# A change to a kernel

A Trainium2 kernel in Tile. Each change is traced through the code before it is run; then its result is given, and at the end why.

## The inputs

The reference program's inputs, by name, type and shape:

~~~text
x: float32 [8, 512, 256]
ctx_1024: float32 [8, 64, 256]
mask_Bx1x1xS2_ff0: float32 [8, 1, 1, 64]
L0_xattn_wq: float32 [256, 256]
L0_xattn_bq: float32 [256]
L0_xattn_wk: float32 [256, 256]
L0_xattn_bk: float32 [256]
L0_xattn_wv: float32 [256, 256]
L0_xattn_bv: float32 [256]
L0_xattn_wo: float32 [256, 256]
L0_xattn_bo: float32 [256]
L0_ffn_w_router: float32 [256]
L0_ffn_w_block: float32 [256, 256]
L1_xattn_Wq: float32 [256, 256]
L1_xattn_bq: float32 [256]
L1_xattn_Wk: float32 [256, 256]
L1_xattn_bk: float32 [256]
L1_xattn_Wv: float32 [256, 256]
L1_xattn_bv: float32 [256]
L1_xattn_Wo: float32 [256, 256]
L1_xattn_bo: float32 [256]
L1_ffn_gate_w: float32 [8, 256]
L1_ffn_gate_up_proj: float32 [8, 2048, 256]
L1_ffn_down_proj: float32 [8, 256, 1024]
~~~

## The kernel

This version passes the check below.

~~~python
from contextlib import ExitStack
import concourse.bass as bass
import concourse.tile as tile
from concourse import mybir
from concourse.masks import make_identity
from concourse._compat import with_exitstack
F32 = mybir.dt.float32
AF = mybir.ActivationFunctionType
ALU = mybir.AluOpType
AX = mybir.AxisListType
PSUM = bass.MemoryType.PSUM
P = 128
B = 8
S = 512
SK = 64
D = 256
H = 16
DK = 16
NC = D // P
HC = H // NC
TB = S // P
NT = B * TB
KEEP = 384
E = 8
TOPK = 2
FF = 1024
NF = FF // P
EPS = 1e-5
VW = 2 * (DK + 1)
@with_exitstack
def xattn_ffn_kernel(ctx: ExitStack, tc: tile.TileContext, a: dict, out: bass.AP):
    nc = tc.nc
    keep = ctx.enter_context(tc.tile_pool(name="keep", bufs=1))
    x_sb = keep.tile([P, NT, D], F32, name="x_sb")
    xnT4 = keep.tile([P, NC, NT * P], F32, name="xnT4")
    comb = keep.tile([P, NT, E], F32, name="comb")
    wpool = ctx.enter_context(tc.tile_pool(name="wpool", bufs=1))
    x_t = a["x"].rearrange("b (t p) d -> b p t d", p=P)
    def load_expert(pool, e):
        wgu = pool.tile([P, NC, 2 * FF], F32, tag="wgu", name=f"wgu_{e}")
        wdn = pool.tile([P, NF, D], F32, tag="wdn", name=f"wdn_{e}")
        for c in range(NC):
            nc.sync.dma_start(wgu[:, c, :], a["guT"][e, c * P : (c + 1) * P, :])
        nc.sync.dma_start(wdn, a["dnT"][e].rearrange("(f p) d -> p f d", p=P))
        return wgu, wdn
    with ExitStack() as front:
        const = front.enter_context(tc.tile_pool(name="const", bufs=1))
        work = front.enter_context(tc.tile_pool(name="work", bufs=2))
        small = front.enter_context(tc.tile_pool(name="small", bufs=4))
        ps_m = front.enter_context(tc.tile_pool(name="ps_m", bufs=3, space=PSUM))
        ps_s = front.enter_context(tc.tile_pool(name="ps_s", bufs=2, space=PSUM))
        ps_t = front.enter_context(tc.tile_pool(name="ps_t", bufs=3, space=PSUM))
        def load_mat(name):
            w = const.tile([P, NC, D], F32, name=f"w_{name}")
            nc.gpsimd.dma_start(w, a[name].rearrange("(c p) o -> p c o", p=P))
            return w
        def load_col(name):
            v = const.tile([P, NC], F32, name=f"c_{name}")
            nc.gpsimd.dma_start(v, a[name])
            return v
        def load_row(name):
            v = const.tile([P, D], F32, name=f"r_{name}")
            nc.gpsimd.dma_start(v, a[name].partition_broadcast(P))
            return v
        ctxT = const.tile([P, NC, B, 2, SK], F32, name="ctxT")
        nc.sync.dma_start(x_sb[:, 0:TB, :], x_t[0])
        for r in range(2):
            for c in range(NC):
                nc.sync.dma_start(
                    ctxT[:, c, :, r, :],
                    a["ctxT"][c * P : (c + 1) * P, :].rearrange("p (b k) -> p b k", b=B),
                )
        layers = []
        for l in range(2):
            layers.append(
                {
                    **{n: load_mat(f"{n}{l}") for n in ("wk", "wv", "wq", "wo")},
                    **{n: load_col(f"{n}{l}") for n in ("bk", "bq")},
                    **{n: load_row(f"{n}{l}") for n in ("bv", "bo")},
                }
            )
        for b in range(1, B):
            nc.sync.dma_start(x_sb[:, b * TB : (b + 1) * TB, :], x_t[b])
        w_block = load_mat("w_block")
        w_router = load_col("w_router")
        gwT = const.tile([P, NC, E], F32, name="gwT")
        nc.gpsimd.dma_start(gwT, a["gwT"].rearrange("(c p) e -> p c e", p=P))
        maskb = const.tile([P, B, SK], F32, name="maskb")
        nc.gpsimd.dma_start(
            maskb.rearrange("p b k -> p (b k)"), a["mask"].partition_broadcast(P)
        )
        first_expert = load_expert(wpool, 0)
        ident = const.tile([P, P], F32, name="ident")
        make_identity(nc, ident)
        headm = const.tile([P, HC], F32, name="headm")
        nc.gpsimd.memset(headm, 1.0)
        nc.gpsimd.affine_select(
            out=headm, in_=headm, compare_op=ALU.is_ge, fill=0.0,
            base=0, pattern=[[-DK, HC]], channel_multiplier=1,
        )
        nc.gpsimd.affine_select(
            out=headm, in_=headm, compare_op=ALU.is_ge, fill=0.0,
            base=DK - 1, pattern=[[DK, HC]], channel_multiplier=-1,
        )
        before = const.tile([P, S], F32, name="before")
        nc.gpsimd.memset(before, 1.0)
        nc.gpsimd.affine_select(
            out=before, in_=before, compare_op=ALU.is_gt, fill=0.0,
            base=S - P, pattern=[[-1, S]], channel_multiplier=1,
        )
        lower = const.tile([P, E, E], F32, name="lower")
        nc.gpsimd.memset(lower, 1.0)
        nc.gpsimd.affine_select(
            out=lower, in_=lower, compare_op=ALU.is_gt, fill=0.0,
            base=0, pattern=[[1, E], [-1, E]], channel_multiplier=0,
        )
        mhalf = const.tile([P, TB], F32, name="mhalf")
        nc.gpsimd.memset(mhalf, -0.5)
        wr_b = const.tile([P, NC, P], F32, name="wr_b")
        for c in range(NC):
            nc.vector.tensor_copy(wr_b[:, c, :], w_router[:, c : c + 1].to_broadcast([P, P]))
        nc.vector.tensor_scalar_mul(maskb, maskb, -1000000000.0)
        def keys_values(l, w):
            nc.vector.tensor_scalar_mul(w["bq"], w["bq"], 0.25)
            kT = const.tile([P, NC, B, SK], F32, name=f"kT_{l}")
            for c in range(NC):
                ps = ps_m.tile([P, B, SK], F32, tag="m", name=f"ps_k_{l}_{c}")
                for k in range(NC):
                    nc.tensor.matmul(
                        ps,
                        lhsT=w["wk"][:, k, c * P : (c + 1) * P],
                        rhs=ctxT[:, k, :, 0, :],
                        start=(k == 0),
                        stop=(k == NC - 1),
                    )
                nc.vector.tensor_scalar_add(kT[:, c], ps, w["bk"][:, c : c + 1])
            vbd = const.tile([P, B, H // 2, VW], F32, name=f"vbd_{l}")
            nc.gpsimd.memset(vbd, 0.0)
            for r in range(2):
                o = r * (DK + 1)
                nc.gpsimd.memset(vbd[r * SK : (r + 1) * SK, :, :, o + DK : o + DK + 1], 1.0)
            bv = w["bv"].rearrange("p (j r d) -> p j r d", r=2, d=DK)
            for b in range(B):
                ps = ps_m.tile([P, H // 2, 2, DK], F32, tag="m", name=f"ps_v_{l}_{b}")
                for k in range(NC):
                    nc.tensor.matmul(
                        ps.rearrange("p j r d -> p (j r d)"),
                        lhsT=ctxT[:, k, b, :, :].rearrange("p r k -> p (r k)"),
                        rhs=w["wv"][:, k, :],
                        start=(k == 0),
                        stop=(k == NC - 1),
                    )
                for r in range(2):
                    rows, o = slice(r * SK, (r + 1) * SK), r * (DK + 1)
                    nc.vector.tensor_tensor(
                        vbd[rows, b, :, o : o + DK], ps[rows, :, r, :], bv[rows, :, r, :], ALU.add
                    )
            w["kT"], w["vbd"] = kT, vbd
        def layernorm(b, ph):
            mv = small.tile([P, TB, nc.vector.BN_AGGR_DIM], F32, tag="mv", name=f"mv_{ph}_{b}")
            for t in range(TB):
                st = small.tile([P, nc.vector.BN_STATS_DIM], F32, tag="st", name=f"st_{ph}_{b}_{t}")
                nc.vector.bn_stats(st, x_sb[:, b * TB + t, :])
                nc.vector.bn_aggr(mv[:, t, :], st)
            ve = small.tile([P, TB], F32, tag="ve", name=f"ve_{ph}_{b}")
            nc.vector.tensor_scalar_add(ve, mv[:, :, 1], EPS)
            rstd = small.tile([P, TB], F32, tag="rstd", name=f"rstd_{ph}_{b}")
            nc.gpsimd.tensor_tensor(rstd, ve, mhalf, ALU.pow)
            xn = work.tile([P, TB, D], F32, tag="xn", name=f"xn_{ph}_{b}")
            for t in range(TB):
                nc.vector.tensor_scalar(
                    xn[:, t, :],
                    x_sb[:, b * TB + t, :],
                    mv[:, t, 0:1],
                    rstd[:, t : t + 1],
                    ALU.subtract,
                    ALU.mult,
                )
            return xn
        def transposed(xn, dst, b, ph):
            for c in range(NC):
                ps = ps_t.tile([P, S], F32, tag="t", name=f"ps_x_{ph}_{b}_{c}")
                for t in range(TB):
                    nc.tensor.transpose(
                        ps[:, t * P : (t + 1) * P], xn[:, t, c * P : (c + 1) * P], ident
                    )
                nc.scalar.copy(dst[:, c, :], ps)
        def attention_in(b, ph, w):
            xn = layernorm(b, ph)
            for t in range(TB):
                nc.gpsimd.tensor_tensor(
                    x_sb[:, b * TB + t, :], x_sb[:, b * TB + t, :], w["bo"], ALU.add
                )
            xT = work.tile([P, NC, S], F32, tag="xT", name=f"xT_{ph}_{b}")
            transposed(xn, xT, b, ph)
            qT = work.tile([P, NC, S], F32, tag="qT", name=f"qT_{ph}_{b}")
            for c in range(NC):
                ps = ps_m.tile([P, S], F32, tag="m", name=f"ps_q_{ph}_{b}_{c}")
                for k in range(NC):
                    nc.tensor.matmul(
                        ps,
                        lhsT=w["wq"][:, k, c * P : (c + 1) * P],
                        rhs=xT[:, k, :],
                        start=(k == 0),
                        stop=(k == NC - 1),
                    )
                nc.scalar.activation(
                    qT[:, c, :], ps, AF.Identity, bias=w["bq"][:, c : c + 1], scale=0.25
                )
            kbd = work.tile([P, NC, HC, SK], F32, tag="kbd", name=f"kbd_{ph}_{b}")
            for c in range(NC):
                nc.vector.tensor_tensor(
                    kbd[:, c],
                    w["kT"][:, c, b, :].unsqueeze(1).to_broadcast([P, HC, SK]),
                    headm.unsqueeze(2).to_broadcast([P, HC, SK]),
                    ALU.mult,
                )
            return qT, kbd
        def attention_tile(b, t, ph, w, qT, kbd, masked):
            n = f"{ph}_{b}_{t}"
            rows = slice(t * P, (t + 1) * P)
            cx = work.tile([P, NC, HC // 2, 2, DK], F32, tag="cx", name=f"cx_{n}")
            for c in range(NC):
                sc = ps_s.tile([P, HC, SK], F32, tag="s", name=f"sc_{n}_{c}")
                nc.tensor.matmul(
                    sc.rearrange("p h k -> p (h k)"),
                    lhsT=qT[:, c, rows],
                    rhs=kbd[:, c].rearrange("p h k -> p (h k)"),
                    start=True,
                    stop=True,
                )
                ex = work.tile([P, HC, SK], F32, tag="ex", name=f"ex_{n}_{c}", bufs=3)
                src = sc
                if masked:
                    nc.vector.tensor_tensor(
                        ex, sc, maskb[:, b, :].unsqueeze(1).to_broadcast([P, HC, SK]), ALU.add
                    )
                    src = ex
                mx = small.tile([P, HC], F32, tag="mx", name=f"mx_{n}_{c}")
                nc.vector.tensor_reduce(mx, src, AX.X, ALU.max)
                nc.vector.tensor_tensor(
                    ex, src, mx.unsqueeze(2).to_broadcast([P, HC, SK]), ALU.subtract
                )
                nc.scalar.activation(ex, ex, AF.Exp)
                pt = ps_t.tile([P, HC // 2, P], F32, tag="t", name=f"pt_{n}_{c}")
                for j in range(HC // 2):
                    nc.tensor.transpose(
                        pt[:, j, :],
                        ex[:, 2 * j : 2 * j + 2, :].rearrange("p h k -> p (h k)"),
                        ident,
                    )
                pT = work.tile([P, HC // 2, P], F32, tag="pT", name=f"pT_{n}_{c}")
                nc.scalar.copy(pT, pt)
                po = ps_m.tile([P, HC // 2, 2, DK + 1], F32, tag="m", name=f"po_{n}_{c}")
                for j in range(HC // 2):
                    nc.tensor.matmul(
                        po[:, j].rearrange("p r d -> p (r d)"),
                        lhsT=pT[:, j, :],
                        rhs=w["vbd"][:, b, c * (HC // 2) + j, :],
                        start=True,
                        stop=True,
                    )
                rs = small.tile([P, HC // 2, 2, 1], F32, tag="rs", name=f"rs_{n}_{c}")
                nc.vector.reciprocal(rs, po[:, :, :, DK : DK + 1])
                nc.vector.tensor_tensor(
                    cx[:, c],
                    po[:, :, :, 0:DK],
                    rs.to_broadcast([P, HC // 2, 2, DK]),
                    ALU.mult,
                )
            ct = ps_t.tile([P, NC, P], F32, tag="t", name=f"ct_{n}")
            for c in range(NC):
                nc.tensor.transpose(ct[:, c, :], cx[:, c].rearrange("p j r d -> p (j r d)"), ident)
            cT = work.tile([P, NC, P], F32, tag="cT", name=f"cT_{n}")
            nc.scalar.copy(cT, ct)
            py = ps_m.tile([P, D], F32, tag="m", name=f"py_{n}")
            for c in range(NC):
                nc.tensor.matmul(
                    py, lhsT=cT[:, c, :], rhs=w["wo"][:, c, :], start=(c == 0), stop=(c == NC - 1)
                )
            nc.vector.tensor_tensor(x_sb[:, b * TB + t, :], py, x_sb[:, b * TB + t, :], ALU.add)
        def attention(ph, w, masked):
            ready = attention_in(0, ph, w)
            for b in range(B):
                qT, kbd = ready
                if b + 1 < B:
                    ready = attention_in(b + 1, ph, w)
                for t in range(TB):
                    attention_tile(b, t, ph, w, qT, kbd, masked)
        keys_values(0, layers[0])
        attention(0, layers[0], False)
        keys_values(1, layers[1])
        for b in range(B):
            xn = layernorm(b, 1)
            xT = work.tile([P, NC, S], F32, tag="xT", name=f"xT_1_{b}")
            transposed(xn, xT, b, 1)
            ps = ps_s.tile([P, S], F32, tag="s", name=f"ps_r_{b}")
            for c in range(NC):
                nc.tensor.matmul(
                    ps, lhsT=wr_b[:, c, :], rhs=xT[:, c, :], start=(c == 0), stop=(c == NC - 1)
                )
            srow = work.tile([P, TB, P], F32, tag="qT", name=f"srow_{b}")
            nc.scalar.copy(srow.rearrange("p t q -> p (t q)"), ps)
            junk = work.tile([P, TB, P], F32, tag="kbd", name=f"junk_{b}")
            nc.vector.tensor_tensor(
                junk, srow, ident.unsqueeze(1).to_broadcast([P, TB, P]), ALU.mult
            )
            scol = small.tile([P, TB], F32, tag="scol", name=f"scol_{b}")
            nc.vector.tensor_reduce(scol, junk, AX.X, ALU.add)
            more = small.tile([P, TB], F32, tag="more", name=f"more_{b}")
            ties = small.tile([P, TB], F32, tag="ties", name=f"ties_{b}")
            sflat = srow.rearrange("p t q -> p (t q)")
            jflat = junk.rearrange("p t q -> p (t q)")
            for t in range(TB):
                nc.vector.tensor_scalar(
                    jflat, sflat, scol[:, t : t + 1], None, ALU.is_gt, ALU.add,
                    accum_out=more[:, t : t + 1],
                )
                nc.vector.scalar_tensor_tensor(
                    jflat[:, : (t + 1) * P],
                    sflat[:, : (t + 1) * P],
                    scol[:, t : t + 1],
                    before[:, S - (t + 1) * P :],
                    ALU.is_equal,
                    ALU.mult,
                    accum_out=ties[:, t : t + 1],
                )
            nc.vector.tensor_tensor(more, more, ties, ALU.add)
            sel = small.tile([P, TB], F32, tag="sel", name=f"sel_{b}")
            nsel = small.tile([P, TB], F32, tag="nsel", name=f"nsel_{b}")
            nc.vector.tensor_scalar(sel, more, float(KEEP), None, ALU.is_lt)
            nc.vector.tensor_scalar(nsel, more, float(KEEP), None, ALU.is_ge)
            for t in range(TB):
                py = ps_m.tile([P, D], F32, tag="m", name=f"pf_{b}_{t}")
                for c in range(NC):
                    nc.tensor.matmul(
                        py,
                        lhsT=xT[:, c, t * P : (t + 1) * P],
                        rhs=w_block[:, c, :],
                        start=(c == 0),
                        stop=(c == NC - 1),
                    )
                ge = work.tile([P, D], F32, tag="cx", name=f"ge_{b}_{t}")
                nc.scalar.activation(ge, py, AF.Gelu_apprx_tanh)
                xt = x_sb[:, b * TB + t, :]
                nc.vector.scalar_tensor_tensor(
                    ge, ge, sel[:, t : t + 1], xt, ALU.mult, ALU.add
                )
                nc.vector.scalar_tensor_tensor(
                    xt, xn[:, t, :], nsel[:, t : t + 1], ge, ALU.mult, ALU.add
                )
        attention(2, layers[1], True)
        lg = const.tile([P, NT, E], F32, name="lg")
        for b in range(B):
            xn = layernorm(b, 3)
            transposed(xn, xnT4[:, :, b * S : (b + 1) * S], b, 3)
            ps = ps_m.tile([P, TB, E], F32, tag="m", name=f"ps_g_{b}")
            for t in range(TB):
                for c in range(NC):
                    nc.tensor.matmul(
                        ps[:, t, :],
                        lhsT=xnT4[:, c, b * S + t * P : b * S + (t + 1) * P],
                        rhs=gwT[:, c, :],
                        start=(c == 0),
                        stop=(c == NC - 1),
                    )
            nc.vector.tensor_copy(lg[:, b * TB : (b + 1) * TB, :], ps)
        hf = NT // 2
        shape = [P, hf, E, E]
        for g in range(2):
            l = lg[:, g * hf : (g + 1) * hf, :]
            mine = l.unsqueeze(3).to_broadcast(shape)
            theirs = l.unsqueeze(2).to_broadcast(shape)
            high = work.tile(shape, F32, tag="xT", name=f"high_{g}")
            tie = work.tile(shape, F32, tag="qT", name=f"tie_{g}")
            nc.vector.tensor_tensor(high, theirs, mine, ALU.is_gt)
            nc.vector.tensor_tensor(tie, theirs, mine, ALU.is_equal)
            nc.vector.tensor_tensor(tie, tie, lower.unsqueeze(1).to_broadcast(shape), ALU.mult)
            nc.vector.tensor_tensor(high, high, tie, ALU.add)
            rank = small.tile([P, hf, E], F32, tag="rank", name=f"rank_{g}", bufs=2)
            nc.vector.tensor_reduce(rank, high, AX.X, ALU.add)
            nc.vector.tensor_scalar(rank, rank, float(TOPK), None, ALU.is_lt)
            gm = small.tile([P, hf], F32, tag="gm", name=f"gm_{g}", bufs=2)
            nc.vector.tensor_reduce(gm, l, AX.X, ALU.max)
            nc.vector.tensor_tensor(
                l, l, gm.unsqueeze(2).to_broadcast([P, hf, E]), ALU.subtract
            )
            nc.scalar.activation(l, l, AF.Exp)
            nc.vector.tensor_tensor(l, l, rank, ALU.mult)
            gs = small.tile([P, hf], F32, tag="gs", name=f"gs_{g}", bufs=2)
            nc.vector.tensor_reduce(gs, l, AX.X, ALU.add)
            nc.vector.reciprocal(gs, gs)
            nc.vector.tensor_tensor(
                comb[:, g * hf : (g + 1) * hf, :],
                l,
                gs.unsqueeze(2).to_broadcast([P, hf, E]),
                ALU.mult,
            )
    wpool2 = ctx.enter_context(tc.tile_pool(name="wpool2", bufs=1))
    moe = ctx.enter_context(tc.tile_pool(name="moe", bufs=2))
    ps_gu = ctx.enter_context(tc.tile_pool(name="ps_gu", bufs=5, space=PSUM))
    ps_o = ctx.enter_context(tc.tile_pool(name="ps_o", bufs=3, space=PSUM))
    out_t = out.rearrange("b (t p) d -> b p t d", p=P)
    def gate_up(e, b, wgu):
        h = moe.tile([P, NF, S], F32, tag="h", name=f"h_{e}_{b}")
        for f in range(NF):
            pair = []
            for half in range(2):
                ps = ps_gu.tile([P, S], F32, tag="gu", name=f"gu_{e}_{b}_{f}_{half}")
                o = half * FF + f * P
                for c in range(NC):
                    nc.tensor.matmul(
                        ps,
                        lhsT=wgu[:, c, o : o + P],
                        rhs=xnT4[:, c, b * S : (b + 1) * S],
                        start=(c == 0),
                        stop=(c == NC - 1),
                    )
                pair.append(ps)
            sg = moe.tile([P, S], F32, tag="sg", name=f"sg_{e}_{b}_{f}")
            nc.scalar.activation(sg, pair[0], AF.Silu)
            nc.vector.tensor_tensor(h[:, f, :], sg, pair[1], ALU.mult)
        return h
    def down(e, b, wdn, h):
        for t in range(TB):
            ps = ps_o.tile([P, D], F32, tag="o", name=f"o_{e}_{b}_{t}")
            for f in range(NF):
                nc.tensor.matmul(
                    ps,
                    lhsT=h[:, f, t * P : (t + 1) * P],
                    rhs=wdn[:, f, :],
                    start=(f == 0),
                    stop=(f == NF - 1),
                )
            i = b * TB + t
            nc.vector.scalar_tensor_tensor(
                x_sb[:, i, :], ps, comb[:, i, e : e + 1], x_sb[:, i, :], ALU.mult, ALU.add
            )
            if e == E - 1:
                nc.sync.dma_start(out_t[b, :, t, :], x_sb[:, i, :])
    weights = first_expert
    pending = None
    for e in range(E):
        ahead = load_expert(wpool if e % 2 else wpool2, e + 1) if e + 1 < E else None
        for b in range(B):
            h = gate_up(e, b, weights[0])
            if pending is not None:
                down(*pending)
            pending = (e, b, weights[1], h)
        weights = ahead
    down(*pending)
def kernel(**inputs):
    import numpy as _np
    import concourse.bacc as _bacc
    import concourse.tile as _tile
    from concourse import mybir as _mybir
    from concourse.bass_utils import run_bass_kernel_spmd as _run
    g = {k: _np.asarray(v) for k, v in inputs.items()}
    def cols(v):
        return v.reshape(NC, P).T
    lay = {
        "x": g["x"],
        "ctxT": g["ctx_1024"].reshape(B * SK, D).T,
        "mask": g["mask_Bx1x1xS2_ff0"].reshape(B * SK),
        "w_router": cols(g["L0_ffn_w_router"]),
        "w_block": g["L0_ffn_w_block"],
        "gwT": g["L1_ffn_gate_w"].T,
        "guT": g["L1_ffn_gate_up_proj"].transpose(0, 2, 1),
        "dnT": g["L1_ffn_down_proj"].transpose(0, 2, 1),
    }
    for n in "qkvo":
        lay[f"w{n}0"] = g[f"L0_xattn_w{n}"].T
        lay[f"w{n}1"] = g[f"L1_xattn_W{n}"]
        for l in range(2):
            bias = g[f"L{l}_xattn_b{n}"]
            lay[f"b{n}{l}"] = cols(bias) if n in "qk" else bias
    nc = _bacc.Bacc("TRN2", target_bir_lowering=False, num_devices=1)
    arrays, args = {}, {}
    for name, v in lay.items():
        v = _np.ascontiguousarray(v)
        arrays[f"in_{name}_dram"] = v
        args[name] = nc.dram_tensor(
            f"in_{name}_dram", v.shape, _mybir.dt.from_np(v.dtype), kind="ExternalInput"
        ).ap()
    out = nc.dram_tensor("out_0_dram", (B, S, D), F32, kind="ExternalOutput").ap()
    with _tile.TileContext(nc) as tc:
        xattn_ffn_kernel(tc, args, out)
    r = _run(nc, [arrays], core_ids=[0])
    return r.results[0]["out_0_dram"]
~~~

## The check

Each version is built for the chip and then run in the instruction-level simulator with its race detector on. The run must end, and the outputs must be finite and agree with the reference within bounds. A version can fail by a data race, a semaphore race, a deadlock, NaN or inf, wrong values, a read of memory that it has not written, or a refusal by the build. The simulator fills memory that was never written with NaN and refuses most reads of bytes that still belong to an earlier tile. Tile gives a tile its slot at its first write; tiles of one tag take their slots in the order in which the code first writes them, while other ready work may be reordered; a deadlock over slots is found when the kernel is built.

## Change 1, to the kernel above

~~~diff
--- before.py
+++ after.py
@@ -1,10 +1,11 @@
-from contextlib import ExitStack
+from contextlib import ExitStack, nullcontext
 import concourse.bass as bass
 import concourse.tile as tile
 from concourse import mybir
 from concourse.masks import make_identity
 from concourse._compat import with_exitstack
 F32 = mybir.dt.float32
+I32 = mybir.dt.int32
 AF = mybir.ActivationFunctionType
 ALU = mybir.AluOpType
 AX = mybir.AxisListType
@@ -26,23 +27,27 @@
 FF = 1024
 NF = FF // P
 EPS = 1e-5
+QROWS = B * S
+RW = D + 4
+NFULL = 25
+NREST = 21
+BIG = 65536.0
 VW = 2 * (DK + 1)
 @with_exitstack
 def xattn_ffn_kernel(ctx: ExitStack, tc: tile.TileContext, a: dict, out: bass.AP):
     nc = tc.nc
     keep = ctx.enter_context(tc.tile_pool(name="keep", bufs=1))
     x_sb = keep.tile([P, NT, D], F32, name="x_sb")
-    xnT4 = keep.tile([P, NC, NT * P], F32, name="xnT4")
-    comb = keep.tile([P, NT, E], F32, name="comb")
-    wpool = ctx.enter_context(tc.tile_pool(name="wpool", bufs=1))
+    ident = keep.tile([P, P], F32, name="ident")
+    make_identity(nc, ident)
+    job_e = keep.tile([P, NFULL + NREST], F32, name="job_e")
+    jobs = keep.tile([P, 2, NFULL + NREST], I32, name="jobs")
+    pad = keep.tile([P, NREST], I32, name="pad")
+    wpool = ctx.enter_context(tc.tile_pool(name="wpool", bufs=2))
+    dram = ctx.enter_context(tc.tile_pool(name="dram", bufs=1, space=bass.MemoryType.DRAM))
+    xs = dram.tile([E * QROWS + 2 * P, RW], F32, name="xs")
     x_t = a["x"].rearrange("b (t p) d -> b p t d", p=P)
-    def load_expert(pool, e):
-        wgu = pool.tile([P, NC, 2 * FF], F32, tag="wgu", name=f"wgu_{e}")
-        wdn = pool.tile([P, NF, D], F32, tag="wdn", name=f"wdn_{e}")
-        for c in range(NC):
-            nc.sync.dma_start(wgu[:, c, :], a["guT"][e, c * P : (c + 1) * P, :])
-        nc.sync.dma_start(wdn, a["dnT"][e].rearrange("(f p) d -> p f d", p=P))
-        return wgu, wdn
+    out_t = out.rearrange("b (t p) d -> b p t d", p=P)
     with ExitStack() as front:
         const = front.enter_context(tc.tile_pool(name="const", bufs=1))
         work = front.enter_context(tc.tile_pool(name="work", bufs=2))
@@ -89,9 +94,6 @@
         nc.gpsimd.dma_start(
             maskb.rearrange("p b k -> p (b k)"), a["mask"].partition_broadcast(P)
         )
-        first_expert = load_expert(wpool, 0)
-        ident = const.tile([P, P], F32, name="ident")
-        make_identity(nc, ident)
         headm = const.tile([P, HC], F32, name="headm")
         nc.gpsimd.memset(headm, 1.0)
         nc.gpsimd.affine_select(
@@ -156,7 +158,7 @@
                         vbd[rows, b, :, o : o + DK], ps[rows, :, r, :], bv[rows, :, r, :], ALU.add
                     )
             w["kT"], w["vbd"] = kT, vbd
-        def layernorm(b, ph):
+        def layernorm(b, ph, xn=None):
             mv = small.tile([P, TB, nc.vector.BN_AGGR_DIM], F32, tag="mv", name=f"mv_{ph}_{b}")
             for t in range(TB):
                 st = small.tile([P, nc.vector.BN_STATS_DIM], F32, tag="st", name=f"st_{ph}_{b}_{t}")
@@ -166,7 +168,8 @@
             nc.vector.tensor_scalar_add(ve, mv[:, :, 1], EPS)
             rstd = small.tile([P, TB], F32, tag="rstd", name=f"rstd_{ph}_{b}")
             nc.gpsimd.tensor_tensor(rstd, ve, mhalf, ALU.pow)
-            xn = work.tile([P, TB, D], F32, tag="xn", name=f"xn_{ph}_{b}")
+            if xn is None:
+                xn = work.tile([P, TB, D], F32, tag="xn", name=f"xn_{ph}_{b}")
             for t in range(TB):
                 nc.vector.tensor_scalar(
                     xn[:, t, :],
@@ -350,104 +353,358 @@
                     xt, xn[:, t, :], nsel[:, t : t + 1], ge, ALU.mult, ALU.add
                 )
         attention(2, layers[1], True)
-        lg = const.tile([P, NT, E], F32, name="lg")
-        for b in range(B):
-            xn = layernorm(b, 3)
-            transposed(xn, xnT4[:, :, b * S : (b + 1) * S], b, 3)
+        rt = front.enter_context(tc.tile_pool(name="rt", bufs=1))
+        zrow = const.tile([P, RW], F32, name="zrow")
+        nc.vector.memset(zrow, 0.0)
+        xs_q = xs.rearrange("(q p) w -> p q w", p=P)
+        nq = QROWS // P
+        for e in range(E):
+            nc.sync.dma_start(
+                xs_q[:, e * nq : (e + 1) * nq, :], zrow.unsqueeze(1).to_broadcast([P, nq, RW])
+            )
+        nc.sync.dma_start(
+            xs_q[:, E * nq : E * nq + 2, :], zrow.unsqueeze(1).to_broadcast([P, 2, RW])
+        )
+        ids = const.tile([P, NT], I32, name="ids")
+        nc.gpsimd.iota(ids, pattern=[[P, NT]], base=0, channel_multiplier=1)
+        tri = const.tile([P, P], F32, name="tri")
+        nc.gpsimd.memset(tri, 1.0)
+        nc.gpsimd.affine_select(
+            out=tri, in_=tri, compare_op=ALU.is_gt, fill=0.0,
+            base=0, pattern=[[1, P]], channel_multiplier=-1,
+        )
+        ones = const.tile([P, P], F32, name="ones")
+        nc.gpsimd.memset(ones, 1.0)
+        qbase = const.tile([P, TB, E], F32, name="qbase")
+        for e in range(E):
+            nc.gpsimd.memset(qbase[:, :, e : e + 1], float(e * QROWS))
+        eno = const.tile([P, E], F32, name="eno")
+        for e in range(E):
+            nc.gpsimd.memset(eno[:, e : e + 1], float(e))
+        seen = const.tile([P, TB + 1, E], F32, name="seen")
+        nc.vector.memset(seen[:, TB, :], 0.0)
+        def route(b):
+            for t in range(TB):
+                nc.sync.dma_start(out_t[b, :, t, :], x_sb[:, b * TB + t, :])
+            xr = rt.tile([P, TB, RW], F32, tag="xr", name=f"xr_{b}", bufs=2)
+            layernorm(b, 3, xr[:, :, 0:D])
+            xT = work.tile([P, NC, S], F32, tag="xT", name=f"xT_3_{b}")
+            transposed(xr, xT, b, 3)
             ps = ps_m.tile([P, TB, E], F32, tag="m", name=f"ps_g_{b}")
             for t in range(TB):
                 for c in range(NC):
                     nc.tensor.matmul(
                         ps[:, t, :],
-                        lhsT=xnT4[:, c, b * S + t * P : b * S + (t + 1) * P],
+                        lhsT=xT[:, c, t * P : (t + 1) * P],
                         rhs=gwT[:, c, :],
                         start=(c == 0),
                         stop=(c == NC - 1),
                     )
-            nc.vector.tensor_copy(lg[:, b * TB : (b + 1) * TB, :], ps)
-        hf = NT // 2
-        shape = [P, hf, E, E]
-        for g in range(2):
-            l = lg[:, g * hf : (g + 1) * hf, :]
+            l = rt.tile([P, TB, E], F32, tag="l", name=f"l_{b}")
+            nc.vector.tensor_copy(l, ps)
+            shape = [P, TB, E, E]
             mine = l.unsqueeze(3).to_broadcast(shape)
             theirs = l.unsqueeze(2).to_broadcast(shape)
-            high = work.tile(shape, F32, tag="xT", name=f"high_{g}")
-            tie = work.tile(shape, F32, tag="qT", name=f"tie_{g}")
+            high = work.tile(shape, F32, tag="qT", name=f"high_{b}")
+            tie = work.tile(shape, F32, tag="kbd", name=f"tie_{b}")
             nc.vector.tensor_tensor(high, theirs, mine, ALU.is_gt)
             nc.vector.tensor_tensor(tie, theirs, mine, ALU.is_equal)
             nc.vector.tensor_tensor(tie, tie, lower.unsqueeze(1).to_broadcast(shape), ALU.mult)
             nc.vector.tensor_tensor(high, high, tie, ALU.add)
-            rank = small.tile([P, hf, E], F32, tag="rank", name=f"rank_{g}", bufs=2)
-            nc.vector.tensor_reduce(rank, high, AX.X, ALU.add)
-            nc.vector.tensor_scalar(rank, rank, float(TOPK), None, ALU.is_lt)
-            gm = small.tile([P, hf], F32, tag="gm", name=f"gm_{g}", bufs=2)
+            sel = rt.tile([P, TB, E], F32, tag="sel4", name=f"sel4_{b}")
+            nc.vector.tensor_reduce(sel, high, AX.X, ALU.add)
+            nc.vector.tensor_scalar(sel, sel, float(TOPK), None, ALU.is_lt)
+            nc.vector.tensor_copy(seen[:, 0, :], seen[:, TB, :])
+            for t in range(TB):
+                nc.vector.tensor_tensor(seen[:, t + 1, :], seen[:, t, :], sel[:, t, :], ALU.add)
+            pc = ps_m.tile([P, TB, E], F32, tag="m", name=f"pc_{b}")
+            nc.tensor.matmul(pc, lhsT=tri, rhs=sel, start=True, stop=False)
+            nc.tensor.matmul(pc, lhsT=ones, rhs=seen[:, 0:TB, :], start=False, stop=True)
+            gm = rt.tile([P, TB], F32, tag="gm", name=f"gm_{b}")
             nc.vector.tensor_reduce(gm, l, AX.X, ALU.max)
             nc.vector.tensor_tensor(
-                l, l, gm.unsqueeze(2).to_broadcast([P, hf, E]), ALU.subtract
+                l, l, gm.unsqueeze(2).to_broadcast([P, TB, E]), ALU.subtract
             )
             nc.scalar.activation(l, l, AF.Exp)
-            nc.vector.tensor_tensor(l, l, rank, ALU.mult)
-            gs = small.tile([P, hf], F32, tag="gs", name=f"gs_{g}", bufs=2)
+            nc.vector.tensor_tensor(l, l, sel, ALU.mult)
+            gs = rt.tile([P, TB], F32, tag="gs", name=f"gs_{b}")
             nc.vector.tensor_reduce(gs, l, AX.X, ALU.add)
             nc.vector.reciprocal(gs, gs)
             nc.vector.tensor_tensor(
-                comb[:, g * hf : (g + 1) * hf, :],
-                l,
-                gs.unsqueeze(2).to_broadcast([P, hf, E]),
-                ALU.mult,
-            )
-    wpool2 = ctx.enter_context(tc.tile_pool(name="wpool2", bufs=1))
+                l, l, gs.unsqueeze(2).to_broadcast([P, TB, E]), ALU.mult
+            )
+            place = rt.tile([P, TB, E], F32, tag="place", name=f"place_{b}")
+            nc.vector.tensor_tensor(place, pc, qbase, ALU.add)
+            nc.vector.scalar_tensor_tensor(place, place, -BIG, sel, ALU.add, ALU.mult)
+            ends = rt.tile([P, TB, 2], F32, tag="ends", name=f"ends_{b}")
+            nc.vector.tensor_reduce(ends[:, :, 0], place, AX.X, ALU.min)
+            first = rt.tile([P, TB, E], F32, tag="first", name=f"first_{b}")
+            nc.vector.tensor_tensor(
+                first, place, ends[:, :, 0:1].to_broadcast([P, TB, E]), ALU.is_equal
+            )
+            other = rt.tile([P, TB, E], F32, tag="other", name=f"other_{b}")
+            nc.vector.tensor_tensor(other, sel, first, ALU.subtract)
+            both = rt.tile([P, TB, E], F32, tag="both", name=f"both_{b}")
+            nc.vector.tensor_tensor(both, place, other, ALU.mult)
+            nc.vector.tensor_reduce(ends[:, :, 1], both, AX.X, ALU.min)
+            slots = rt.tile([P, TB, 2], I32, tag="slots", name=f"slots_{b}")
+            nc.vector.tensor_scalar_add(slots, ends, BIG)
+            nc.vector.tensor_copy(
+                xr[:, :, D : D + 1].bitcast(I32), ids[:, b * TB : (b + 1) * TB].unsqueeze(2)
+            )
+            for mask, src, col in (
+                (first, eno.unsqueeze(1).to_broadcast([P, TB, E]), 1),
+                (first, l, 2),
+                (other, l, 3),
+            ):
+                part = rt.tile([P, TB, E], F32, tag="part", name=f"part_{b}_{col}")
+                nc.vector.tensor_tensor(part, src, mask, ALU.mult)
+                nc.vector.tensor_reduce(xr[:, :, D + col], part, AX.X, ALU.add)
+            for t in range(TB):
+                for k in range(TOPK):
+                    nc.gpsimd.indirect_dma_start(
+                        out=xs,
+                        out_offset=bass.IndirectOffsetOnAxis(ap=slots[:, t, k : k + 1], axis=0),
+                        in_=xr[:, t, :],
+                        in_offset=None,
+                    )
+        for b in range(B):
+            route(b)
+        pn = ps_m.tile([P, E], F32, tag="m", name="pn")
+        nc.tensor.matmul(pn, lhsT=ones, rhs=seen[:, TB, :], start=True, stop=True)
+        cnt = const.tile([P, E], F32, name="cnt")
+        nc.vector.tensor_copy(cnt, pn)
+        def steps(name, n, first, step):
+            v = const.tile([P, n], F32, name=name)
+            nc.gpsimd.iota(
+                v, pattern=[[step, n]], base=first, channel_multiplier=0,
+                allow_small_or_imprecise_dtypes=True,
+            )
+            return v
+        def counted(name, v, thr, n, op):
+            m = work.tile([P, E, n], F32, tag="kbd", name="m_" + name)
+            nc.vector.tensor_tensor(
+                m,
+                v.unsqueeze(2).to_broadcast([P, E, n]),
+                thr.unsqueeze(1).to_broadcast([P, E, n]),
+                op,
+            )
+            r = const.tile([P, E], F32, name=name)
+            nc.vector.tensor_reduce(r, m, AX.X, ALU.add)
+            return r
+        def before_of(name, v):
+            m = rt.tile([P, E, E], F32, tag="m_before", name="m_" + name)
+            nc.vector.tensor_tensor(m, v.unsqueeze(1).to_broadcast([P, E, E]), lower, ALU.mult)
+            r = const.tile([P, E], F32, name=name)
+            nc.vector.tensor_reduce(r, m, AX.X, ALU.add)
+            return r
+        def listed(name, n, upto):
+            j = steps("j_" + name, n, 0, 1)
+            m = rt.tile([P, n, E], F32, tag="ml_" + name, name="ml_" + name)
+            c = upto.unsqueeze(1).to_broadcast([P, n, E])
+            nc.vector.tensor_tensor(m, c, j.unsqueeze(2).to_broadcast([P, n, E]), ALU.is_le)
+            ex = const.tile([P, n], F32, name="ex_" + name)
+            nc.vector.tensor_reduce(ex, m, AX.X, ALU.add)
+            nc.vector.tensor_tensor(m, m, c, ALU.mult)
+            at = const.tile([P, n], F32, name="at_" + name)
+            nc.vector.tensor_reduce(at, m, AX.X, ALU.max)
+            nc.vector.tensor_tensor(at, j, at, ALU.subtract)
+            return ex, at
+        full = counted("full", cnt, steps("thr_f", 16, 256, 256), 16, ALU.is_ge)
+        full_b = before_of("full_b", full)
+        used = const.tile([P, E], F32, name="used")
+        nc.vector.tensor_scalar(used, full_b, -1.0, float(NFULL), ALU.mult, ALU.add)
+        nc.vector.tensor_tensor(used, used, full, ALU.min)
+        nc.vector.tensor_scalar_max(used, used, 0.0)
+        left = const.tile([P, E], F32, name="left")
+        nc.vector.scalar_tensor_tensor(left, used, -256.0, cnt, ALU.mult, ALU.add)
+        nc.vector.tensor_tensor(full, full, full_b, ALU.add)
+        ex_f, at_f = listed("f", NFULL, full)
+        rest = counted("rest", left, steps("thr_r", 32, 0, 128), 32, ALU.is_gt)
+        rest_b = before_of("rest_b", rest)
+        nc.vector.tensor_tensor(rest, rest, rest_b, ALU.add)
+        ex_r, at_r = listed("r", NREST, rest)
+        own = rt.tile([P, NREST, E], F32, tag="own", name="own")
+        own2 = rt.tile([P, NREST, E], F32, tag="own2", name="own2")
+        shape = [P, NREST, E]
+        nc.vector.tensor_tensor(
+            own,
+            eno.unsqueeze(1).to_broadcast(shape),
+            ex_r.unsqueeze(2).to_broadcast(shape),
+            ALU.is_equal,
+        )
+        nc.vector.tensor_tensor(own2, own, used.unsqueeze(1).to_broadcast(shape), ALU.mult)
+        row_r = const.tile([P, NREST], F32, name="row_r")
+        nc.vector.tensor_reduce(row_r, own2, AX.X, ALU.add)
+        nc.vector.tensor_tensor(own2, own, left.unsqueeze(1).to_broadcast(shape), ALU.mult)
+        nv = const.tile([P, NREST], F32, name="nv")
+        nc.vector.tensor_reduce(nv, own2, AX.X, ALU.add)
+        nc.vector.scalar_tensor_tensor(nv, at_r, -128.0, nv, ALU.mult, ALU.add)
+        nc.vector.tensor_scalar_mul(row_r, row_r, 256.0)
+        nc.vector.scalar_tensor_tensor(row_r, at_r, 128.0, row_r, ALU.mult, ALU.add)
+        nc.vector.scalar_tensor_tensor(row_r, ex_r, float(QROWS), row_r, ALU.mult, ALU.add)
+        nc.vector.tensor_scalar_min(row_r, row_r, float(E * QROWS))
+        nc.vector.tensor_scalar_mul(at_f, at_f, 256.0)
+        nc.vector.scalar_tensor_tensor(at_f, ex_f, float(QROWS), at_f, ALU.mult, ALU.add)
+        nc.vector.tensor_copy(job_e[:, 0:NFULL], ex_f)
+        nc.vector.tensor_scalar_min(job_e[:, NFULL:], ex_r, float(E - 1))
+        nc.vector.tensor_copy(jobs[:, 0, 0:NFULL], at_f)
+        nc.vector.tensor_copy(jobs[:, 0, NFULL:], row_r)
+        nc.vector.tensor_copy(jobs[:, 1, :], job_e)
+        part_no = const.tile([P, 1], F32, name="part_no")
+        nc.gpsimd.iota(
+            part_no, pattern=[[0, 1]], base=0, channel_multiplier=1,
+            allow_small_or_imprecise_dtypes=True,
+        )
+        nc.vector.tensor_tensor(nv, part_no.to_broadcast([P, NREST]), nv, ALU.is_ge)
+        nc.vector.tensor_scalar_mul(pad, nv, BIG)
     moe = ctx.enter_context(tc.tile_pool(name="moe", bufs=2))
-    ps_gu = ctx.enter_context(tc.tile_pool(name="ps_gu", bufs=5, space=PSUM))
-    ps_o = ctx.enter_context(tc.tile_pool(name="ps_o", bufs=3, space=PSUM))
-    out_t = out.rearrange("b (t p) d -> b p t d", p=P)
-    def gate_up(e, b, wgu):
-        h = moe.tile([P, NF, S], F32, tag="h", name=f"h_{e}_{b}")
+    ps_gu = ctx.enter_context(tc.tile_pool(name="ps_gu", bufs=4, space=PSUM))
+    ps_x = ctx.enter_context(tc.tile_pool(name="ps_x", bufs=2, space=PSUM))
+    ps_o = ctx.enter_context(tc.tile_pool(name="ps_o", bufs=2, space=PSUM))
+    out_rows = out.rearrange("b s d -> (b s) d")
+    gu_t = a["guT"].rearrange("e (c p) o -> e p c o", p=P)
+    dn_t = a["dnT"].rearrange("e (f p) o -> e p f o", p=P)
+    last = []
+    def load(j):
+        subs = 2 if j < NFULL else 1
+        with tc.issue_after(last.pop().ins) if last else nullcontext():
+            row = nc.sync.value_load(jobs[0:1, 0, j : j + 1], min_val=0, max_val=E * QROWS)
+            e = nc.sync.value_load(jobs[0:1, 1, j : j + 1], min_val=0, max_val=E - 1)
+        xg = moe.tile([P, 2, RW], F32, tag="xg", name=f"xg_{j}")
+        nc.sync.dma_start(
+            xg[:, 0:subs, :],
+            xs[bass.ds(row, subs * P), :].rearrange("(s p) w -> p s w", p=P),
+        )
+        wgu = wpool.tile([P, NC, 2 * FF], F32, tag="wgu", name=f"wgu_{j}")
+        wdn = wpool.tile([P, NF, D], F32, tag="wdn", name=f"wdn_{j}")
+        for c in range(NC):
+            nc.sync.dma_start(wgu[:, c, :], gu_t[bass.ds(e, 1), :, c, :].rearrange("e p o -> (e p) o"))
+        last.append(
+            nc.sync.dma_start(wdn, dn_t[bass.ds(e, 1), :, :, :].rearrange("e p f o -> (e p) f o"))
+        )
+        return xg, wgu, wdn
+    def enter(j, xg):
+        subs = 2 if j < NFULL else 1
+        ps = ps_x.tile([P, NC, 2, P], F32, tag="x", name=f"ps_x_{j}")
+        for c in range(NC):
+            for s in range(subs):
+                nc.tensor.transpose(ps[:, c, s, :], xg[:, s, c * P : (c + 1) * P], ident)
+        xT = moe.tile([P, NC, 2, P], F32, tag="xjT", name=f"xjT_{j}")
+        nc.scalar.copy(xT[:, :, 0:subs, :], ps[:, :, 0:subs, :])
+        tok = moe.tile([P, 2], I32, tag="tok", name=f"tok_{j}", bufs=3)
+        idc = xg[:, 0:subs, D].bitcast(I32)
+        if j < NFULL:
+            nc.vector.tensor_copy(tok[:, 0:subs], idc)
+        else:
+            nc.vector.tensor_tensor(
+                tok[:, 0:1], idc, pad[:, j - NFULL : j - NFULL + 1], ALU.max
+            )
+        wt = moe.tile([P, 2], F32, tag="wt", name=f"wt_{j}", bufs=3)
+        wt2 = moe.tile([P, 2], F32, tag="wt2", name=f"wt2_{j}")
+        ej = job_e[:, j : j + 1]
+        nc.vector.scalar_tensor_tensor(
+            wt[:, 0:subs], xg[:, 0:subs, D + 1], ej, xg[:, 0:subs, D + 2], ALU.is_equal, ALU.mult
+        )
+        nc.vector.scalar_tensor_tensor(
+            wt2[:, 0:subs], xg[:, 0:subs, D + 1], ej, xg[:, 0:subs, D + 3],
+            ALU.not_equal, ALU.mult,
+        )
+        nc.vector.tensor_tensor(wt[:, 0:subs], wt[:, 0:subs], wt2[:, 0:subs], ALU.add)
+        return xT, tok, wt
+    def gate_up_full(j, xT, wgu):
+        hT = moe.tile([P, NF, 2 * P], F32, tag="hT", name=f"hT_{j}")
         for f in range(NF):
-            pair = []
+            ps = ps_gu.tile([P, 2, 2 * P], F32, tag="gu", name=f"gu_{j}_{f}")
             for half in range(2):
-                ps = ps_gu.tile([P, S], F32, tag="gu", name=f"gu_{e}_{b}_{f}_{half}")
                 o = half * FF + f * P
                 for c in range(NC):
                     nc.tensor.matmul(
-                        ps,
+                        ps[:, half, :],
                         lhsT=wgu[:, c, o : o + P],
-                        rhs=xnT4[:, c, b * S : (b + 1) * S],
+                        rhs=xT[:, c].rearrange("p s q -> p (s q)"),
                         start=(c == 0),
                         stop=(c == NC - 1),
                     )
+            sg = moe.tile([P, 4 * P], F32, tag="sg", name=f"sg_{j}_{f}")
+            nc.scalar.activation(sg[:, 0 : 2 * P], ps[:, 0, :], AF.Silu)
+            nc.vector.tensor_tensor(hT[:, f, :], sg[:, 0 : 2 * P], ps[:, 1, :], ALU.mult)
+        return hT
+    def gate_up_rest(j, xT, wgu):
+        hT = moe.tile([P, NF, 2 * P], F32, tag="hT", name=f"hT_{j}")
+        h = moe.tile([P, FF], F32, tag="h", name=f"h_{j}")
+        for n in range(2):
+            pair = []
+            for half in range(2):
+                o = half * FF + n * 4 * P
+                ps = ps_gu.tile([P, 4 * P], F32, tag="gu", name=f"gr_{j}_{n}_{half}")
+                for c in range(NC):
+                    nc.tensor.matmul(
+                        ps,
+                        lhsT=xT[:, c, 0, :],
+                        rhs=wgu[:, c, o : o + 4 * P],
+                        start=(c == 0),
+                        stop=(c == NC - 1),
+                    )
                 pair.append(ps)
-            sg = moe.tile([P, S], F32, tag="sg", name=f"sg_{e}_{b}_{f}")
+            sg = moe.tile([P, 4 * P], F32, tag="sg", name=f"sg_{j}_{n}")
             nc.scalar.activation(sg, pair[0], AF.Silu)
-            nc.vector.tensor_tensor(h[:, f, :], sg, pair[1], ALU.mult)
-        return h
-    def down(e, b, wdn, h):
-        for t in range(TB):
-            ps = ps_o.tile([P, D], F32, tag="o", name=f"o_{e}_{b}_{t}")
+            nc.vector.tensor_tensor(h[:, n * 4 * P : (n + 1) * 4 * P], sg, pair[1], ALU.mult)
+        return h, hT
+    def turn(j, h, hT):
+        for n in range(2):
+            ps = ps_x.tile([P, 4, P], F32, tag="x", name=f"ps_h_{j}_{n}")
+            for i in range(4):
+                f = n * 4 + i
+                nc.tensor.transpose(ps[:, i, :], h[:, f * P : (f + 1) * P], ident)
+            nc.scalar.copy(hT[:, n * 4 : (n + 1) * 4, 0:P], ps)
+    def down(j, hT, wdn, tok, wt):
+        for s in range(2 if j < NFULL else 1):
+            ps = ps_o.tile([P, D], F32, tag="o", name=f"o_{j}_{s}")
             for f in range(NF):
                 nc.tensor.matmul(
                     ps,
-                    lhsT=h[:, f, t * P : (t + 1) * P],
+                    lhsT=hT[:, f, s * P : (s + 1) * P],
                     rhs=wdn[:, f, :],
                     start=(f == 0),
                     stop=(f == NF - 1),
                 )
-            i = b * TB + t
-            nc.vector.scalar_tensor_tensor(
-                x_sb[:, i, :], ps, comb[:, i, e : e + 1], x_sb[:, i, :], ALU.mult, ALU.add
-            )
-            if e == E - 1:
-                nc.sync.dma_start(out_t[b, :, t, :], x_sb[:, i, :])
-    weights = first_expert
+            was = moe.tile([P, D], F32, tag="was", name=f"was_{j}_{s}")
+            at = bass.IndirectOffsetOnAxis(ap=tok[:, s : s + 1], axis=0)
+            nc.gpsimd.indirect_dma_start(
+                out=was, out_offset=None, in_=out_rows, in_offset=at,
+                bounds_check=B * S - 1, oob_is_err=False,
+            )
+            now = moe.tile([P, D], F32, tag="now", name=f"now_{j}_{s}")
+            nc.vector.scalar_tensor_tensor(now, ps, wt[:, s : s + 1], was, ALU.mult, ALU.add)
+            nc.gpsimd.indirect_dma_start(
+                out=out_rows, out_offset=at, in_=now, in_offset=None,
+                bounds_check=B * S - 1, oob_is_err=False,
+            )
+    order = []
+    for i in range(NFULL):
+        order.append(i)
+        if i >= NFULL - NREST:
+            order.append(NFULL + i - (NFULL - NREST))
+    ahead = load(order[0])
+    entered = enter(order[0], ahead[0])
     pending = None
-    for e in range(E):
-        ahead = load_expert(wpool if e % 2 else wpool2, e + 1) if e + 1 < E else None
-        for b in range(B):
-            h = gate_up(e, b, weights[0])
-            if pending is not None:
-                down(*pending)
-            pending = (e, b, weights[1], h)
-        weights = ahead
+    for i, j in enumerate(order):
+        xg, wgu, wdn = ahead
+        xT, tok, wt = entered
+        if i + 1 < len(order):
+            ahead = load(order[i + 1])
+        if j < NFULL:
+            hT = gate_up_full(j, xT, wgu)
+        else:
+            h, hT = gate_up_rest(j, xT, wgu)
+        if i + 1 < len(order):
+            entered = enter(order[i + 1], ahead[0])
+        if pending is not None:
+            down(*pending)
+        if j >= NFULL:
+            turn(j, h, hT)
+        pending = (j, hT, wdn, tok, wt)
     down(*pending)
 def kernel(**inputs):
     import numpy as _np
~~~

### Trace

1. The hunks in order.
- Imports: `nullcontext`, `I32`.
- Constants: `QROWS`=4096, `RW`=260, `NFULL`=25, `NREST`=21, `BIG`=65536.
- `keep`: loses `xnT4` and `comb`, gains `ident`, `job_e`, `jobs`, `pad`. `wpool` goes to bufs=2, and DRAM tile `xs` is [33024, 260].
- `load_expert` and the early expert load go; `layernorm` takes a destination.
- The gate phase becomes zeroing of `xs`, `route(b)`, scatters and job tables.
- The expert phase becomes 46 jobs with dynamic loads, gathers from `out`, scatters to `out`, and PSUM pools of 4+2+2.

2. Does the front part still fit in SBUF? The sum is close, so bytes with rows rounded up to 32:
- `keep`: 32768+512+192+384+96 = 33952.
- `wpool`: 2·(16384+8192) = 49152.
- `const`, old part without `ident` and `lg`: `ctxT` 8192, nine matrices 18432, columns 160, rows 4096, `gwT` 64, `maskb` 2048, `headm` 32, `before` 2048, `lower` 256, `mhalf` 32, `wr_b` 1024, `kT` 8192, `vbd` 17408 = 61984.
- `const`, new part: about 3840.
- `work`: 32768+2048+6144+4096+2048 = 47104. `small`: 11·4·32 = 1408.
- `rt`: `xr` 8320, route tiles 1024, job tables 3072 = 12416.

The total is 209856. The Trainium skill's page on SBUF gives 224 KiB less 16 KiB of scratch, 212992. It fits by about 3,000 bytes. PSUM holds eight banks in both phases.

3. Are scatter rows unique? `tri` keeps 1 where column > partition, so `lhsT=tri` counts lower partitions of the same tile. `ones` with `seen[:, 0:TB, :]` adds every earlier tile, and `seen[:, 0]` copies `seen[:, TB]`. Both matmuls cover the same 32 columns, start then stop. `place` = pc + 4096e − 65536 is negative where selected (at most 32767−65536) and 0 elsewhere. The min gives the lower expert; `both` with `other` gives the second. All values are exact in fp32. Rows are unique.

4. Is every column of `xr` written before the scatter? 0:256 by `layernorm`, 256 by the id copy, 257 to 259 by the loop with `col` 1, 2, 3. Yes. Rows of `xs` that are never scattered were zeroed: 8·32 blocks plus 2 make 258·128 = 33024, the whole tile. `xs` is a Tile tile, so zeroing, scatters and loads are ordered through its access history.

5. Can there be fewer than 25 full blocks? Assignments total 8192. Remainders modulo 256 over eight experts sum to at most 2040 and to a multiple of 256, so at most 1792. Hence at least 25 blocks exist. `used` caps them at 25 in expert order, and 1792 rows are left. Pieces of 128: 14 plus at most floor(1016/128)=7, so 21. Both constants hold for any routing.

6. Job tables by hand. Suppose every count is 1024: `full`=4 each and cumulative 4, 8, …, 32. Job 0 has ex=0, at=0, row 0. Job 12 has ex=3, at=0, row 12288. Job 24 has ex=6, at=0, row 24576. `used` is 4 for experts 0 to 5, 1 for expert 6, 0 for expert 7; `left` is 768 and 1024, so `rest` is 6 and 8. Rest job 0: ex 6, row 24576+256, nv 768, `pad` all 0. Rest job 14: ex 8, row clipped to 32768, nv 0, all partitions padded. `job_e` is clipped to 7. A 128-row read at 32768 stays inside 33024. Broadcast shapes agree: in `counted`, `cnt` is [P,E] and `thr` is [P,n].

7. Weights. For a row whose first expert equals `ej`, `wt` takes column D+2 and `wt2` gives 0; otherwise D+3. Zero rows give 0. The partial writes `tok[:, 0:1]`, `wt[:, 0:1]` and `xT[:, :, 0:1]` are read only at s=0 in rest jobs. `max(idc, pad)` is exact below 2^24.

8. PSUM groups. `ps[:, 0, :]` closes before `ps[:, 1, :]` starts in the same bank. By the skill's PSUM page a start clears bits, not data, so the finished half survives. `xT[:, c]` is 256 wide.

9. Slot cycle? In iteration i, `load(i+1)` writes `wdn`'s slot of job i−1 while `down(i-1)` comes later in code. That `down` needs `hT_{i-1}`, `wdn_{i-1}` and PE time; `enter(i+1)`, ahead of it in code, needs `xg_{i+1}` but not `wdn_{i+1}`. The `xg` DMA stands ahead of the `wdn` DMA on the sync queue. `issue_after` binds the next value loads behind `wdn_{i+1}`, and `down(i-1)` needs none of them. `tok` and `wt` have three live tiles with bufs=3. `hT` of a rest job is first written in `turn`, after the pending `down`. No cycle. The last trip skips `load` and `enter` and drains with `down`.

10. Ordering on `out`. The sync queue writes x; then gather and scatter run per subtile on gpsimd, and one token is updated by two jobs. Queue order alone would not do, since the skill's DMA page says that two DMAs are unordered without a completion wait. The semaphores come from Tile's tracking of the one underlying tensor. `out` is not a pool tile, and the printed lines do not show whether kernel arguments are tracked; an indirect access would have to be taken as the whole tensor. Nothing printed contradicts that. It remains a risk.

11. Padded rows of `was`. In a rest job, `tok` ≥ 65536 exceeds `B * S - 1`, so with `oob_is_err=False` the gather skips those partitions. `scalar_tensor_tensor(now, ps, wt, was, …)` still reads all 128. What is there? The first rest job is order position 5, after both `was` slots were filled whole by full jobs, so the stale values are finite. `now` in those rows is also skipped by the scatter. Nothing wrong reaches `out`. Whether the simulator counts the gather as writing the whole tile is not shown; if it counts rows, this is a refused read.

12. Operand legality. The GpSimd work (`iota`, `memset`, `affine_select`, indirect DMAs) stays off PSUM. VectorE instructions have at most one PSUM input. The dynamic slices have extent 1 on `e`, so merging `e p` keeps the stride of `p`. No fault.

13. Forecast. Counts, layout, slots and space close. The riskiest new access is the gather into `was` with skipped rows; the scatter's matching `bounds_check=B * S - 1` keeps its values out of the result. Tracking on `out` comes second. A pass is likelier than not, and a refused read of stale `was` rows is the main alternative.

Verdict before the run: it passes the check (chance of passing: 66 in 100).

### Result

The version passed the check.

## Why change 1 passed

A near version produced NaN or inf:

~~~text
NonfiniteError: xs_72 has 31980 nan elements, 96.09375%
~~~

From that version to this one:

~~~diff
--- before.py
+++ after.py
@@ -355,4 +355,15 @@
         attention(2, layers[1], True)
         rt = front.enter_context(tc.tile_pool(name="rt", bufs=1))
+        zrow = const.tile([P, RW], F32, name="zrow")
+        nc.vector.memset(zrow, 0.0)
+        xs_q = xs.rearrange("(q p) w -> p q w", p=P)
+        nq = QROWS // P
+        for e in range(E):
+            nc.sync.dma_start(
+                xs_q[:, e * nq : (e + 1) * nq, :], zrow.unsqueeze(1).to_broadcast([P, nq, RW])
+            )
+        nc.sync.dma_start(
+            xs_q[:, E * nq : E * nq + 2, :], zrow.unsqueeze(1).to_broadcast([P, 2, RW])
+        )
         ids = const.tile([P, NT], I32, name="ids")
         nc.gpsimd.iota(ids, pattern=[[P, NT]], base=0, channel_multiplier=1)
@@ -395,6 +406,6 @@
             mine = l.unsqueeze(3).to_broadcast(shape)
             theirs = l.unsqueeze(2).to_broadcast(shape)
-            high = rt.tile(shape, F32, tag="high", name=f"high_{b}")
-            tie = rt.tile(shape, F32, tag="tie", name=f"tie_{b}")
+            high = work.tile(shape, F32, tag="qT", name=f"high_{b}")
+            tie = work.tile(shape, F32, tag="kbd", name=f"tie_{b}")
             nc.vector.tensor_tensor(high, theirs, mine, ALU.is_gt)
             nc.vector.tensor_tensor(tie, theirs, mine, ALU.is_equal)
@@ -472,5 +483,5 @@
             return v
         def counted(name, v, thr, n, op):
-            m = rt.tile([P, E, n], F32, tag="m_" + name, name="m_" + name)
+            m = work.tile([P, E, n], F32, tag="kbd", name="m_" + name)
             nc.vector.tensor_tensor(
                 m,
~~~

A rest job reads more rows than its expert may have assigned. `load` takes `xs[bass.ds(row, subs * P), :]`, always 128 rows when `j >= NFULL`, while the scatters in `route` write only assigned rows. The 25 full blocks hold only assigned rows. The tail of a short rest block, and the clipped blocks at row 32768, have no other writer than the zeroing.

The near version lacks `zrow` and the DMAs from it. Its message counts 31980 NaN of 96.09375 %, so the region has 33280 elements, which is 128 rows of `RW` = 260. 31980 / 260 = 123, so five rows had been scattered. That fits one 128-row rest load with five real rows; a full job would read 66560 elements. The message names `xs`, not the job, so the rest load is the likely reader.

In the passing version, eight DMAs of 32 blocks and one of 2 cover 258 · 128 = 33024 rows, the whole of `xs`. `pad` and `bounds_check=B * S - 1` discard padded rows at the output, but act only after the load. The rule, from the check text and the message, is that float32 DRAM never written, as in `xs`, reads as NaN and is rejected. What such leftover DRAM bytes would do on a chip was not run.

The trace in hindsight. The forecast was right. Step 4 decided it: rows never scattered were zeroed, over exactly 33024 rows. Step 7 followed the zero rows to weight 0. The byte total 209856, the 25 full blocks, the bound of 21 rest jobs and the table rows all recount.

Step 13 ranked the gather into `was` as riskiest, while the near run shows the padded rows of `xs` as the place that broke. Step 10 rested on whether Tile tracks `out`, and step 11 on how the simulator counts a gather with skipped rows. The pass shows that the check accepted both in this run; neither is settled for a chip.

To carry over. When a change compacts rows by scatter and reads them back in fixed-size blocks, check that rows no scatter reaches are written before the block load. A mask or bounds check at the output does not protect that load.
